# A change to a kernel

A Trainium2 kernel in raw Bass. Each change is traced through the code before it is run; then its result is given, and at the end why.

## The inputs

From the reference program:

~~~python
kernel_name = 'mk_gnn_resnorm_d4_gnn_r32_96f92c'
~~~

The reference program's inputs, by name, type and shape:

~~~text
x: float32 [50000, 128]
src: int32 [25000]
dst: int32 [25000]
edge_attr_128: float32 [25000, 128]
L0_gnn_W: float32 [128, 128]
L0_gnn_b: float32 [128]
L0_gnn_gamma: float32 [128]
L0_gnn_beta: float32 [128]
L1_gnn_weight: float32 [128, 128]
L1_gnn_bias: float32 [128]
L2_gnn_Wq: float32 [128, 128]
L2_gnn_bq: float32 [128]
L2_gnn_Wk: float32 [128, 128]
L2_gnn_bk: float32 [128]
L2_gnn_Wv: float32 [128, 128]
L2_gnn_bv: float32 [128]
L2_gnn_Wo: float32 [128, 128]
L2_gnn_bo: float32 [128]
L2_gnn_Wc: float32 [128, 8]
L2_gnn_bc: float32 [8]
L2_gnn_W1: float32 [128, 512]
L2_gnn_b1: float32 [512]
L2_gnn_W2: float32 [512, 128]
L2_gnn_b2: float32 [128]
L2_gnn_g1: float32 [128]
L2_gnn_be1: float32 [128]
L2_gnn_g2: float32 [128]
L2_gnn_be2: float32 [128]
L3_gnn_W: float32 [128, 128]
L3_gnn_b: float32 [128]
L3_gnn_alpha: float32 []
L3_gnn_gamma: float32 [128]
L3_gnn_beta: float32 [128]
~~~

## The kernel

This version passes the check below. Parts that the changes do not touch are left out, as marked.

~~~python
from contextlib import ExitStack
import concourse.bass as bass
from concourse import mybir
F32 = mybir.dt.float32
BF16 = mybir.dt.bfloat16
FP16 = mybir.dt.float16
I32 = mybir.dt.int32
ALU = mybir.AluOpType
ACT = mybir.ActivationFunctionType
AX = mybir.AxisListType
P = 128
D = 128
N = 50000
E = 25000
NH = 8
HD = D // NH
T = 200
EP = T * P
SC = 4
RE = P - 2
ET = T * RE
TB = 100
GT = 4
EG = T // GT
NJ = 8
NG = N // (P * NJ)
TAILP = (N - NG * P * NJ) // NJ
NCOL = (NG + 1) * NJ
PAD_ID = (NG + 1) * P * NJ - 1
EPS = 1e-5
BIG = 1.0e30
FAR = 1 << 20
def after(n, k=1):
    return n * k + k
class Ctx:
    def __init__(self, nc, stack):
        self.nc, self.stack = nc, stack
        self.sems = []
        self.dram = {}
    def sb(self, stack, name, shape, dt=F32):
        return stack.enter_context(self.nc.sbuf_tensor(name, shape, dt))
    def ps(self, stack, name, shape, dt=F32):
        return stack.enter_context(self.nc.psum_tensor(name, shape, dt))
    def sem(self, stack, name):
        return stack.enter_context(self.nc.semaphore(name))
def clear_semaphores(nc, sems):
    with nc.Block() as block:
        @block.gpsimd
        def _(pool):
            for s in sems:
                pool.sem_clear(s)
def fill(k, eng, table, rows, filled):
    for n in range(NG + 1):
        eng.dma_start(node_rows(table, n, tail(n)), rows[0:tail(n), :, :]).then_inc(filled, 16)
# ... lines 55 to 57 left out
        rows = k.sb(st, "ids_rows_i", [TB, 2, 2, P], I32)
        rows_f = k.sb(st, "ids_rows_f", [TB, 2, 2, P])
        low = k.sb(st, "ids_low_i", [TB, 2, 2, P], I32)
# ... lines 61 to 66 left out
        loaded = k.sem(st, "ids_loaded")
        step = k.sem(st, "ids_step")
        turned = k.sem(st, "ids_turned")
# ... lines 70 to 110 left out
            def _(pe):
                pe.wait_ge(step, 3)
                for a in range(2):
                    for b in range(2):
                        nc.tensor.transpose(pt[:, a, 0, b * TB:(b + 1) * TB], rows_f[:, a, b, :], k.ident[0:TB, 0:TB])
                        last = nc.tensor.transpose(pt[:, a, 1, b * TB:(b + 1) * TB], low_f[:, a, b, :],
                                                   k.ident[0:TB, 0:TB])
                last.then_inc(turned, 1)
# ... lines 119 to 127 left out
        step = k.sem(st, "cst_step")
        with nc.Block() as block:
            @block.gpsimd
            def _(pool):
                nc.gpsimd.iota(it[:, :], pattern=[[1, P]], base=0, channel_multiplier=0).then_inc(made, 1)
                nc.gpsimd.iota(ih[:, :], pattern=[[1, NCOL]], base=0, channel_multiplier=0).then_inc(made, 1)
                nc.gpsimd.iota(ip[:, :], pattern=[[0, 1]], base=0, channel_multiplier=1).then_inc(made, 1)
# ... lines 135 to 163 left out
        scan = k.sb(st, "cnt_scan", [P, NCOL])
        count = k.sb(st, "cnt_count", [P, NCOL])
# ... lines 166 to 170 left out
        whole = k.sb(st, "cnt_whole", [P, NCOL])
# ... lines 172 to 174 left out
        step = k.sem(st, "cnt_step")
# ... lines 176 to 180 left out
            def _(sp):
                for table in (k.agg, k.x3):
                    fill(k, sp, table, k.zeros[:, :].rearrange("p (j d) -> p j d", j=NJ), filled)
                sp.wait_ge(filled, 32 * (NG + 1))
# ... lines 185 to 223 left out
            def _(act):
                act.wait_ge(step, 3)
                nc.scalar.activation(root[:, :], k.degree[:, :], ACT.Sqrt).then_inc(rooted, 1)
# ... lines 227 to 268 left out
        turned = k.ps(st, "rank_turned", [P, 4, P])
# ... lines 270 to 460 left out
        cols = k.sb(st, tag + "_cols", [P, 4, T])
        same = k.sb(st, tag + "_same", [P, T])
        pt = k.ps(st, tag + "_pt", [P, 4, 512])
        s = {x: k.sem(st, f"{tag}_{x}") for x in ("loaded", "stored", "step", "turned", "shifted")}
# ... lines 465 to 486 left out
                        nc.vector.tensor_copy(row3[:, :, c, :], row4[:, :, :, c]).then_inc(s["step"], 1)
                    dve.wait_ge(s["turned"], 1)
                    for c in range(3):
                        nc.vector.tensor_copy(cols[:, c, :], pt[:, c, 0:T]).then_inc(s["step"], 1)
                    dve.wait_ge(s["step"], 7)
                    nc.vector.tensor_copy(order.id_col[:, :], cols[:, 0, :]).then_inc(s["step"], 1)
                    nc.vector.tensor_copy(order.eid[:, :], cols[:, 2, :]).then_inc(s["step"], 1)
# ... lines 494 to 496 left out
                nc.vector.tensor_copy(cols[:, 3, :], pt[:, 3, 0:T]).then_inc(s["step"], 1)
# ... lines 498 to 509 left out
                nc.vector.tensor_copy(order.last_idx[:, :], cols[:, 3, :]).then_inc(s["step"], 1)
# ... lines 511 to 520 left out
                    pe.sem_inc(s["turned"], 1)
# ... lines 522 to 526 left out
SS = 3
def segment_sum_phase(k, order, table, width, index, dest, tag, weigh, project=None, bias=None,
                      beside=None):
# ... lines 530 to 532 left out
        rows = k.sb(st, tag + "_rows", [P, SS, GT, width])
# ... lines 534 to 549 left out
        got, put = k.gathered, k.scattered
# ... lines 551 to 557 left out
        sems = list(s.values())
# ... lines 559 to 712 left out
    def __init__(self, id_row, id_col, prev_col, last_idx, payload=None, eid=None):
        self.id_row, self.id_col, self.prev_col, self.last_idx = id_row, id_col, prev_col, last_idx
        self.payload, self.eid = payload, eid
class Chain:
    def __init__(self, eng, sem, steps):
        self.eng, self.sem, self.steps = eng, sem, steps
    def begin(self, n):
        self.n, self.count = n, 0
    def link(self, ins):
        self.count += 1
        ins.then_inc(self.sem, 1)
        self.eng.wait_ge(self.sem, self.n * self.steps + self.count)
# ... lines 725 to 744 left out
def node_rows(table, n, p, width=D):
    at = slice(n * P * NJ, n * P * NJ + p * NJ) if isinstance(n, int) else bass.ds(n * (P * NJ), P * NJ)
    return table[at, :].rearrange("(p j) d -> p j d", p=p)
def tail(n):
    return P if n < NG else TAILP
class Linear:
    def __init__(self, k, st, tag, weight, bias=None, cols=NJ, out=None, spare=None):
        self.k, self.weight, self.bias, self.cols = k, weight, bias, cols
        banks = cols // 4
        self.turned_ps = spare or [k.ps(st, f"{tag}_tps{b}", [P, 4, P]) for b in range(banks)]
        self.out = out or [k.ps(st, f"{tag}_out{b}", [P, 4, D]) for b in range(banks)]
        self.turned_sb = k.sb(st, f"{tag}_tsb", [P, cols, P])
        self.turned = k.sem(st, tag + "_turned")
        self.copied = k.sem(st, tag + "_copied")
        self.made = k.sem(st, tag + "_made")
        self.free = k.sem(st, tag + "_free")
        self.sems = [self.turned, self.copied, self.made, self.free]
# ... lines 762 to 789 left out
    def __init__(self, k, st, tag, cols=NJ, eps=EPS, factor=1.0, slots=2, floor=None):
        self.k, self.cols, self.eps, self.factor, self.floor = k, cols, eps, factor, floor
        self.stats = k.sb(st, tag + "_stats", [P, slots, cols, 6])
        self.mean, self.gap, self.var, self.root, self.scale, self.shift = (
            k.sb(st, f"{tag}_{x}", [P, slots, cols]) for x in ("mean", "gap", "var", "root", "scale", "shift"))
        self.bias = k.sb(st, tag + "_bias", [P, 1])
# ... lines 796 to 798 left out
        self.shifted = k.sem(st, tag + "_shifted")
        self.steps = k.sem(st, tag + "_steps")
        self.set = k.sem(st, tag + "_set")
        self.sems = [self.seen, self.rooted, self.scaled, self.shifted, self.steps, self.set]
# ... lines 803 to 823 left out
    def square_root(self, act, n, u, p):
        act.wait_ge(self.seen, n + 1)
        act.wait_ge(self.set, 1)
        if self.floor is not None:
            self.k.nc.scalar.activation(self.root[0:p, u, :], self.var[0:p, u, :], ACT.Sqrt).then_inc(self.rooted, 1)
            return
        self.k.nc.scalar.activation(self.root[0:p, u, :], self.var[0:p, u, :], ACT.Sqrt, bias=self.bias[0:p, 0:1],
                                    scale=self.factor / D).then_inc(self.rooted, 1)
# ... lines 832 to 853 left out
        def keep(name, shape, dt=F32):
# ... lines 855 to 865 left out
        def passing(name, shape, dt=F32):
# ... lines 867 to 872 left out
        self.ps = k.ps(inner, "pre_ps", [P, 512])
        self.w_ps = k.ps(inner, "pre_w_ps", [P, 512])
        self.loaded, self.step, self.made, self.exp = (k.sem(inner, "pre_" + x) for x in ("loaded", "step", "made", "exp"))
        self.sems = [self.loaded, self.step, self.made, self.exp]
# ... lines 877 to 898 left out
    def tensor(self, n):
        k, pe = self.k, self.k.nc.tensor
        if n == 14:
            pe.wait_ge(self.loaded, self.all_in)
            pe.matmul(self.ps[0:3, 0:3 * D], self.be1[:, :], self.w[:, :, :].rearrange("p i d -> p (i d)"), start=True,
                      stop=True)
            pe.transpose(self.w_ps[:, 0:D], self.mean_w[:, :], k.ident[:, :]).then_inc(self.made, 1)
    def scalar(self):
        self.k.nc.scalar.wait_ge(self.loaded, self.all_in)
        self.k.nc.scalar.activation(self.k.mean_mix[:, 1:2], self.k.mean_mix[:, 0:1], ACT.Exp, scale=-1.0)\
            .then_inc(self.exp, 1)
# ... lines 910 to 1001 left out
            def _(pool):
                send_payloads(k, pool, s["used"])
# ... lines 1004 to 1055 left out
            def _(act):
                ready.scalar()
                act.wait_ge(s["pstep"], 4)
                nc.scalar.activation(work[:, 0, :], vb[:, 0:D], ACT.Sqrt, bias=k.eps[:, 0:1]).then_inc(s["astep"], 1)
# ... lines 1060 to 1085 left out
def split_biases(k, st, tag, biases, parts=None):
# ... lines 1087 to 1091 left out
        step = k.sem(inner, tag + "_step")
# ... lines 1093 to 1118 left out
CS = 4
# ... lines 1120 to 1143 left out
        norm = Norm(k, st, "cap_norm", eps=EPS / 4, slots=CS)
# ... lines 1145 to 1148 left out
        own = k.sb(st, "cap_own", [P, SC, GT, D])
# ... lines 1150 to 1342 left out
    def __init__(self, k, st):
        self.id_col = k.sb(st, "w_id", [P, T])
        self.own, self.far, self.last = (k.sb(st, "w_" + x, [P, T], I32) for x in ("own", "far", "last"))
# ... lines 1346 to 1351 left out
        cols = k.sb(st, "wo_cols", [P, 3, T])
# ... lines 1353 to 1356 left out
        ends = k.sb(st, "wo_ends", [P, 2, T])
# ... lines 1358 to 1366 left out
            def _(sp):
                for rows, first in ((row4, 0), (next4, 1)):
                    sp.dma_start(rows[:, :, :, :], k.sorted4[first:first + ET, :]
                                 .rearrange("(b r e) c -> r b e c", b=2, e=RE)).then_inc(s["loaded"], 16)
# ... lines 1371 to 1386 left out
                v.tensor_copy(row3[:, :, 2, 0:RE], next4[:, :, :, 0]).then_inc(s["rows"], 1)
# ... lines 1388 to 1439 left out
RT = 2 * GT
RU = T // RT
RF = 3
# ... lines 1443 to 1447 left out
def routing_phase(k, wide, steps):
    nc = k.nc
    with ExitStack() as st:
        def sb(name, shape, dt=F32):
            return k.sb(st, "ro_" + name, shape, dt)
        mask = sb("mask", [P, RF, RT, RE])
        far = sb("far", [P, RF, RT, D])
        both = sb("both", [P, RF, RT, D])
# ... lines 1456 to 1458 left out
        dots, logs, inv, score, weight = (sb(x, [P, 2, RT * NH]) for x in ("dots", "logs", "inv", "score", "weight"))
# ... lines 1460 to 1464 left out
        end_ps = k.ps(st, "ro_end", [P, RT, D])
# ... lines 1466 to 1473 left out
        sems = list(s.values())
# ... lines 1475 to 1481 left out
        own, sent = y, far
# ... lines 1483 to 1499 left out
        with nc.Block() as block:
# ... lines 1501 to 1587 left out
                def values(step):
                    def stage(n):
                        g, u = (step - 1) * RU + n, ((step - 1) * RU + n) % RF
                        pool.wait_ge(s[f"both_in{u}"], nth(g))
                        pool.wait_ge(s["weighed"], RU + g + 1)
                        pool.wait_ge(s["summed"], g + 1)
                        nc.gpsimd.tensor_tensor(by_head(k.vals[real, n * RT:(n + 1) * RT, :]),
                                                by_head(both[real, u, :, :]), per_head(weight[real, n % 2, :], RE),
                                                ALU.mult).then_inc(s["valued"], 1)
                    return stage
# ... lines 1598 to 1612 left out
            def _(dve):
# ... lines 1614 to 1616 left out
                def first_scores(n):
# ... lines 1618 to 1627 left out
                    ids = wide.id_col[:, n * RT:(n + 1) * RT].unsqueeze(2).broadcast_to([P, RT, RE])
# ... lines 1629 to 1651 left out
                def project(step):
# ... lines 1653 to 1686 left out
            def _(act):
                nc.scalar.preload_act_table_set("natural_log_exp_and_others")
                def first_weights(n):
# ... lines 1690 to 1693 left out
                    nc.scalar.activation(weight[:, w, :], dots[:, w, :], ACT.Exp).then_inc(s["weighed"], 1)
                def copy_ends(step):
                    def stage(n):
# ... lines 1697 to 1699 left out
                        nc.scalar.activation(end_out[:, :, :], end_ps[0:2, :, :], ACT.Copy).then_inc(s["end_copied"], 1)
# ... lines 1701 to 1707 left out
                def squares(step):
                    def stage(n):
# ... lines 1710 to 1715 left out
                        nc.scalar.activation(y[real, w, :, :], acc[w][real, :, :], ACT.Copy).then_inc(s["copied"], 1)
# ... lines 1717 to 1735 left out
                def weigh(step):
                    def stage(n):
# ... lines 1738 to 1740 left out
                        nc.scalar.activation(weight[real, w, :], score[real, w, :], ACT.Exp).then_inc(s["weighed"], 1)
# ... lines 1742 to 1790 left out
        clear_semaphores(nc, sems)
CH = 16
CT = 13
CE = CT * P
CW = T // CT
# ... lines 1796 to 1802 stand in the diff
        rows = k.sb(st, "sc_rows", [P, SC, C, 2 * D])
        attr = k.sb(st, "sc_attr", [P, 2, GT, D])
        xin = k.sb(st, "sc_xin", [P, 2, C, D])
# ... lines 1806 to 1811 left out
        dots = k.sb(st, "sc_dots", [P, GT, NH])
        norm = Norm(k, st, "sc_norm", cols=C, eps=EPS * EPS, factor=1.0 + EPS)
        t_ps = [k.ps(st, f"sc_t{b}", [P, GT, P]) for b in range(3)]
        out_ps = [k.ps(st, f"sc_o{b}", [P, GT, D]) for b in range(3)]
        attr_ps = k.ps(st, "sc_attr_ps", [P, 512])
# ... lines 1817 to 1822 stand in the diff
        full = E // (GT * P)
        assert full % 2 == 0 and full + 2 == EG
        def run(*stages):
            pipeline(EG, *((lambda g, f=f: f(g, g // 2, g % 2, P), lag) for f, lag in stages))
        with nc.Block() as block:
            @block.sync
            def _(sp):
                edge_attr = k.a["edge_attr_128"]
                def load(g, i, u, p):
                    sp.wait_ge(s["attr_free"], g + 1)
                    if not isinstance(g, int) or g < full:
                        at = slice(g * (GT * P), (g + 1) * (GT * P)) if isinstance(g, int) else bass.ds(g * (GT * P), GT * P)
                        sp.dma_start(attr[:, u, :, :], edge_attr[at, :].rearrange("(t p) d -> p t d", p=P))\
                          .then_inc(s[f"attr{u}"], 16)
                    elif g == full:
                        at, left = full * GT * P, E - full * GT * P
# ... lines 1839 to 1843 left out
                    else:
                        sp.sem_inc(s[f"attr{u}"], 16)
                def put(g, i, u, p):
                    sp.wait_ge(s["value"], g + 2)
                    at = slice(g * (GT * P), (g + 1) * (GT * P)) if isinstance(g, int) else bass.ds(g * (GT * P), GT * P)
                    sp.dma_start(k.values[at, 0:D].rearrange("(t p) d -> p t d", p=P), value[:, u, :, :])\
                      .then_inc(s[f"value_put{u}"], 16)
# ... lines 1851 to 1857 stand in the diff
            def _(pool):
                for g in range(EG):
# ... lines 1860 to 1869 left out
            def _(dve):
# ... lines 1871 to 1873 left out
                dve.sem_inc(s["scored"], 1)
# ... lines 1875 to 1881 left out
                def normalise(g, i, u, p):
                    norm.normalise(dve, g, u, P, xn[:, u, :, :], xin[:, u, :, :]).then_inc(s["normed"], 1)
                def score(g, i, u, p):
# ... lines 1885 to 1888 left out
                    nc.vector.tensor_reduce(dots[:, :, :], terms[:, :, :].rearrange("p t (h d) -> p t h d", h=NH),
                                            AX.X, ALU.add).then_inc(s["dots"], 1)
                    dve.wait_ge(s["dots"], g + 1)
                    nc.vector.tensor_tensor(k.scores[:, slice(g * GT, g * GT + GT) if isinstance(g, int) else bass.ds(g * GT, GT), :],
# ... lines 1893 to 1899 stand in the diff
                    act.wait_ge(s["turned"], g + 1)
                    act.wait_ge(s["made"], g + 1)
                    for b in range(2):
                        nc.scalar.activation(x_t[:, b * GT:(b + 1) * GT, :], t_ps[b][:, :, :], ACT.Copy)
                    nc.scalar.activation(attr_t[:, :, :], t_ps[2][:, :, :], ACT.Copy).then_inc(s["copied"], 1)
                def values(g, i, u, p):
                    act.wait_ge(s["made"], g + 2)
                    act.wait_ge(s["scored"], g + 1)
                    nc.scalar.activation(query[:, :, :], out_ps[0][:, :, :], ACT.Copy).then_inc(s["query"], 1)
                    act.wait_ge(s[f"value_put{u}"], i * 16 + 16)
# ... lines 1910 to 1916 stand in the diff
                pe.sem_inc(s["attr_free"], 2)
                def turn(g, i, u, p):
                    pe.wait_ge(s["normed"], g + 1)
                    pe.wait_ge(s["copied"], g + 1)
                    pe.wait_ge(s[f"attr{u}"], i * 16 + 16)
                    for j in range(C):
                        nc.tensor.transpose(t_ps[j // GT][:, j % GT, :], xn[:, u, j, :], k.ident[:, :])
# ... lines 1924 to 1927 left out
                    pe.sem_inc(s["attr_free"], 1)
                def project(g, i, u, p):
                    pe.wait_ge(s["copied"], g + 2)
# ... lines 1931 to 1937 left out
                    add_bias(attr_ps[:, 0:GT * NH], k.bc_parts)
                    for j in range(GT):
                        mm = nc.tensor.matmul(attr_ps[:, j * NH:(j + 1) * NH], attr_t[:, j, :], k.wc[:, :],
                                              start=False, stop=j == GT - 1, skip_group_check=True)
                    mm.then_inc(s["made"], 1)
# ... lines 1943 to 2119 stand in the diff
        self.k = k
        def sb(name, shape):
            return k.sb(st, "si_" + name, shape)
        self.b2 = k.b2
        self.both = sb("both", [P, 2, NJ, 2 * D])
        self.xin, self.x2, self.rest = (sb(x, [P, 2, NJ, D]) for x in ("xin", "x2", "rest"))
        self.norm = Norm(k, st, "si_norm")
        names = ["ready0", "ready1", "added", "x2_made", "rest_made", "x2_put0", "x2_put1", "rest_put0", "rest_put1"]
        self.s = {x: k.sem(st, "si_" + x) for x in names}
        self.sems = list(self.s.values()) + self.norm.sems
# ... lines 2130 to 2133 left out
    def load(self, n):
        s, sp, u = self.s, self.k.nc.sync, n % 2
# ... lines 2136 to 2139 left out
        sp.dma_start(self.both[0:tail(n), u, :, :], node_rows(self.k.layer1, n, tail(n), 2 * D))\
          .then_inc(s[f"ready{u}"], 16)
    def store(self, n):
        s, sp, u = self.s, self.k.nc.sync, n % 2
# ... lines 2144 to 2146 left out
        sp.dma_start(node_rows(self.k.x2, n, tail(n)), self.x2[0:tail(n), u, :, :]).then_inc(s[f"x2_put{u}"], 16)
        sp.wait_ge(s["rest_made"], n + 1)
        sp.dma_start(node_rows(self.k.rest, n, tail(n)), self.rest[0:tail(n), u, :, :]).then_inc(s[f"rest_put{u}"], 16)
    def close_sync(self, sp):
        for what in ("x2_put", "rest_put"):
            sp.wait_ge(self.s[what + "0"], 16 * (NG // 2 + 1))
            sp.wait_ge(self.s[what + "1"], 16 * (NG // 2))
    def open_vector(self, dve):
        self.norm.prepare(dve)
    def add(self, n):
# ... lines 2157 to 2159 left out
        dve.wait_ge(s[f"ready{u}"], n // 2 * 16 + 16)
# ... lines 2161 to 2184 left out
    def normalise(self, n):
# ... lines 2186 to 2191 left out
        self.norm.normalise_on_act(act, n, u, p, self.x2[:, u, :, :], self.xin[:, u, :, :]).then_inc(s["x2_made"], 1)
    def open_tensor(self, pe):
        pass
TL = 3
XS = 4
def transformer_phase(k, by_src):
# ... lines 2198 to 2200 left out
    with ExitStack() as st:
        def sb(name, shape):
            return k.sb(st, "tf_" + name, shape)
        w1, w2, b1, g2, be2 = k.w1, k.w2, k.b1, k.g2, k.be2
        x2, msum, rest = (sb(x, [P, TL, NJ, D]) for x in ("x2", "msum", "rest"))
# ... lines 2206 to 2230 left out
        with nc.Block() as block:
            @block.sync
            def _(sp):
                def load(n):
# ... lines 2235 to 2248 left out
                sp.dma_start(last_id[:, :], by_src.id_row[0:EP].rearrange("(r g e) -> r g e", r=1, e=GT * P)[:, :, GT * P - 1],
                             allow_slow_non_contiguous=True).then_inc(s["last_in"], 16)
# ... lines 2251 to 2276 left out
            def _(dve):
# ... lines 2278 to 2290 left out
                def first(n):
# ... lines 2292 to 2383 left out
        clear_semaphores(nc, [x for norm in norms for x in norm.sems] + list(s.values()))
class OwnPart:
    def __init__(self, k, st):
        nc, a = k.nc, k.a
        self.k = k
        def sb(name, shape):
            return k.sb(st, "op_" + name, shape)
        self.w_t, self.bias, self.beta = k.mean_wt, k.mean_bias, k.mean_beta
        self.gamma, self.mix, self.floor = k.mean_gamma, k.mean_mix, k.mean_floor
        self.x3, self.part, self.own, self.shifted = (sb(x, [P, 2, NJ, D]) for x in ("x3", "part", "own", "shifted"))
# ... lines 2394 to 2399 left out
        self.sems = list(self.s.values()) + self.conv.sems
# ... lines 2401 to 2405 left out
        s, sp, u = self.s, self.k.nc.sync, n % 2
# ... lines 2407 to 2414 left out
        s, sp, u = self.s, self.k.nc.sync, n % 2
# ... lines 2416 to 2422 left out
    def close_sync(self, sp):
        for what in ("own_put", "shift_put"):
            sp.wait_ge(self.s[what + "0"], 16 * (NG // 2 + 1))
            sp.wait_ge(self.s[what + "1"], 16 * (NG // 2))
# ... lines 2427 to 2475 left out
ML = 3
def mean_layer_phase(k, own_part, out):
    nc = k.nc
    with ExitStack() as st:
        def sb(name, shape):
            return k.sb(st, "ml_" + name, shape)
        agg, own, shifted = (sb(x, [P, ML, NJ, D]) for x in ("agg", "own", "shifted"))
# ... lines 2483 to 2490 left out
        with nc.Block() as block:
            @block.sync
            def _(sp):
                def load(tile, table, what, free):
# ... lines 2495 to 2546 left out
            def _(act):
                act.sem_inc(conv.copied, 1)
                def normalise(n):
# ... lines 2550 to 2563 left out
            def _(pe):
                pe.sem_inc(conv.made, 1)
                def turn(n):
                    pe.wait_ge(s[f"agg_in{n % ML}"], nth(n))
                    conv.turn(pe, n, tail(n), agg[:, n % ML, :, :])
                pipeline(NG + 1, (turn, 0), (lambda n: conv.product(pe, n, tail(n)), 0))
        clear_semaphores(nc, [x for norm in norms for x in norm.sems] + conv.sems + list(s.values()))
ROUTING_STEPS = 4
def build(nc, a, out):
# ... lines 2573 to 2575 left out
    with ExitStack() as st:
# ... lines 2577 to 2581 left out
        k.dst_row = nc.dram_tensor("dst_row", (EP + 1,), F32, kind="Internal").ap()
        k.sorted4 = nc.dram_tensor("sorted4", (EP, 4), I32, kind="Internal").ap()
        k.sorted_row = nc.dram_tensor("sorted_row", (EP + 1,), F32, kind="Internal").ap()
        k.agg = nc.dram_tensor("agg", (N, D), F32, kind="Internal").ap()
# ... lines 2586 to 2589 left out
        k.far = nc.dram_tensor("far", (RU, P, RT * D), F32, kind="Internal").ap()
        k.both = nc.dram_tensor("both", (RU, P, RT * D), F32, kind="Internal").ap()
        k.values = nc.dram_tensor("values", (EP, D + NH), F32, kind="Internal").ap()
        k.msum = nc.dram_tensor("msum", (N, D), F32, kind="Internal").ap()
# ... lines 2594 to 2596 left out
        k.own = nc.dram_tensor("own", (N, D), F32, kind="Internal").ap()
        k.shifted = nc.dram_tensor("shifted", (N, D), F32, kind="Internal").ap()
        k.x2 = nc.dram_tensor("x2", (N, D), F32, kind="Internal").ap()
        k.rest = nc.dram_tensor("rest", (N, D), F32, kind="Internal").ap()
# ... lines 2601 to 2607 left out
        k.zeros = k.sb(st, "zeros", [P, NJ * D])
# ... lines 2609 to 2612 left out
        k.ident = k.sb(st, "ident", [P, P])
# ... lines 2614 to 2620 left out
        by_dst = Order(k.dst_row, k.id_col[:, 0, 1, :], k.sb(st, "d_prev", [P, T]), k.sb(st, "d_last", [P, T], I32))
        by_src = Order(k.sorted_row, k.sb(st, "s_id", [P, T]), k.sb(st, "s_prev", [P, T]),
                       k.sb(st, "s_last", [P, T], I32), k.sorted4, k.sb(st, "s_eid", [P, T], I32))
        ready = Prepared(k, st)
# ... lines 2625 to 2627 left out
        k.before = k.sb(early, "before", [P, P])
        k.earlier = k.sb(early, "earlier", [P, P])
# ... lines 2630 to 2647 left out
        with ExitStack() as routing:
            k.end_mask = k.sb(routing, "end_mask", [P, T, 2])
            k.handed = k.sb(routing, "handed", [TB, 2, 2, T])
            wide = Wide(k, routing)
            wide_order_phase(k, wide)
            capsules_phase(k, wide)
# ... lines 2654 to 2661 stand in the diff
                rows[:, :, D:D + NH].unsqueeze(3).broadcast_to([P, GT, NH, HD]), ALU.mult)
        with ExitStack() as second:
            second_input = SecondInput(k, second)
            segment_sum_phase(k, by_src, k.values, D + NH, by_src.eid, k.msum, "msg", by_head, k.wo[:, :],
# ... lines 2666 to 2668 left out
        with ExitStack() as meaning:
# ... lines 2670 to 2690 left out
~~~

## The check

Each version is built for the chip and then run in the instruction-level simulator with its race detector on. The run must end, and the outputs must be finite and agree with the reference within bounds. A version can fail by a data race, a semaphore race, a deadlock, NaN or inf, wrong values, a read of memory that it has not written, or a refusal by the build. The simulator fills memory that was never written with NaN and refuses most reads of bytes that still belong to an earlier tile.

## Change 1, to the kernel above

~~~diff
--- before.py
+++ after.py
@@ -1796,7 +1796,7 @@
 CR = T - CW * CT
 assert CW == CH - 1
 Q = NH * CH
-def scores_phase(k, o):
+def scores_phase(k, o, ends):
     nc = k.nc
     C = 2 * GT
     with ExitStack() as st:
@@ -1817,6 +1817,7 @@
         names = ["attr0", "attr1", "attr_tail", "attr_free", "added", "normed", "turned", "copied",
                  "made", "query", "value", "value_put0", "value_put1", "product", "dots", "scored", "cleared"]
         s = {x: k.sem(st, "sc_" + x) for x in names}
+        ends.begin(st)
         in0 = list(k.gather_base)
         for u in range(SC):
             k.gather_base[u] += (EG + SC - 1 - u) // SC * 32 * GT
@@ -1851,7 +1852,8 @@
                 sp.wait_ge(s["cleared"], 1)
                 for u in range(2):
                     sp.sem_inc(s[f"value_put{u}"], 16)
-                run((load, 0), (put, 3))
+                run((load, 0), (put, 3), (lambda g, i, u, p: ends.sync(g), 0))
+                ends.close_sync()
                 for u in range(2):
                     sp.wait_ge(s[f"value_put{u}"], 16 * (EG // 2) + 16)
             @block.gpsimd
@@ -1893,7 +1895,7 @@
                                             dots[:, :, :],
                                             attr_ps[:, 0:GT * NH].rearrange("p (t h) -> p t h", h=NH),
                                             ALU.add).then_inc(s["scored"], 1)
-                run((normalise, 1), (score, 2), (add, 0))
+                run((normalise, 1), (score, 2), (add, 0), (lambda g, i, u, p: ends.vector(g), 0))
             @block.scalar
             def _(act):
                 def copy(g, i, u, p):
@@ -1910,7 +1912,8 @@
                     nc.scalar.activation(value[:, u, :, :], out_ps[2][:, :, :], ACT.Copy).then_inc(s["value"], 1)
                 act.sem_inc(s["copied"], 1)
                 act.sem_inc(s["value"], 1)
-                run((values, 2), (copy, 1), (lambda g, i, u, p: norm.square_root(act, g, u, p), 0))
+                run((values, 2), (copy, 1), (lambda g, i, u, p: norm.square_root(act, g, u, p), 0),
+                    (lambda g, i, u, p: ends.scalar(g), 0))
             @block.tensor
             def _(pe):
                 pe.sem_inc(s["made"], 1)
@@ -1943,177 +1946,217 @@
                 def add_bias(out, parts):
                     nc.tensor.matmul(out, k.ones_bias[:, :], parts[:, :, :].rearrange("r t d -> r (t d)"), start=True,
                                      stop=False, skip_group_check=True)
-                run((turn, 1), (project, 1))
-        clear_semaphores(nc, norm.sems + list(s.values()))
-def softmax_phase(k, o):
+                run((turn, 1), (project, 1), (lambda g, i, u, p: ends.tensor(g), 0))
+        clear_semaphores(nc, norm.sems + list(s.values()) + ends.sems)
+class EdgeEnds:
+    def __init__(self, k, st, o):
+        def sb(name, shape):
+            return k.sb(st, "ee_" + name, shape)
+        self.k, self.o = k, o
+        self.ids, self.flags = sb("ids", [Q, CE + 2]), sb("flags", [Q, 6])
+        self.keep, self.gate, self.edge, self.far = (sb(x, [Q, 2, CE]) for x in ("keep", "gate", "edge", "far"))
+        self.row, self.row_far = sb("row", [1, 4, Q]), sb("row_far", [1, 4, Q])
+        self.low = sb("low", [Q, 1])
+    def begin(self, st):
+        k = self.k
+        self.bo_rows = k.sb(st, "ee_bo_rows", [P, NJ, D])
+        self.row_ps = k.ps(st, "ee_row_ps", [P, 4, Q])
+        self.s = {x: k.sem(st, "ee_" + x) for x in ("set", "loaded", "kept", "flagged", "rows", "placed", "edged", "bo_in",
+                                                    "msum_filled")}
+        self.sems = list(self.s.values())
+    def sync(self, n):
+        k, s, o, ids = self.k, self.s, self.o, self.ids
+        sp = k.nc.sync
+        if n < NJ:
+            sp.dma_start(self.bo_rows[:, n, :], k.a["L2_gnn_bo"].partition_broadcast(P)).then_inc(s["bo_in"], 16)
+        if 2 <= n < 2 + NH:
+            if n == 2:
+                sp.wait_ge(s["set"], 1)
+            q = (n - 2) * CH
+            whole = o.id_row[0:CW * CE].rearrange("(c e) -> c e", c=CW)
+            sp.dma_start(ids[q:q + CW, 1:CE + 1], whole).then_inc(s["loaded"], 16)
+            sp.dma_start(ids[q + CW:q + CH, 1:CR * P + 1], o.id_row[CW * CE:EP].rearrange("(c e) -> c e", c=1))\
+              .then_inc(s["loaded"], 16)
+            sp.dma_start(ids[q:q + CW, CE + 1:CE + 2], o.id_row[1:CW * CE + 1].rearrange("(c e) -> c e", c=CW)
+                         [:, CE - 1:CE], allow_slow_non_contiguous=True).then_inc(s["loaded"], 16)
+            sp.dma_start(ids[q + 1:q + CH, 0:1], whole[:, CE - 1:CE], allow_slow_non_contiguous=True)\
+              .then_inc(s["loaded"], 16)
+        if n == 12:
+            sp.wait_ge(s["bo_in"], 16 * NJ)
+        for b in (2 * (n - 12), 2 * (n - 12) + 1):
+            if 0 <= b <= NG:
+                sp.dma_start(node_rows(k.msum, b, tail(b)), self.bo_rows[0:tail(b), :, :]).then_inc(s["msum_filled"], 16)
+    def close_sync(self):
+        self.k.nc.sync.wait_ge(self.s["msum_filled"], 16 * (NG + 1))
+    def vector(self, n):
+        s, v, ids, keep, flags, row = self.s, self.k.nc.vector, self.ids, self.keep, self.flags, self.row
+        own = ids[:, 1:CE + 1]
+        if n == 0:
+            v.memset(self.low[:, :], -BIG)
+            v.memset(ids[:, :], -7.0).then_inc(s["set"], 1)
+        if n == 14:
+            v.wait_ge(s["loaded"], 16 * 4 * NH)
+            v.tensor_tensor(keep[:, 0, :], own, ids[:, 0:CE], ALU.is_equal).then_inc(s["kept"], 1)
+            v.tensor_tensor(flags[:, 2:3], ids[:, 1:2], ids[:, CE:CE + 1], ALU.is_equal).then_inc(s["flagged"], 1)
+        if n == 15:
+            v.tensor_tensor(keep[:, 1, :], own, ids[:, 2:CE + 2], ALU.is_equal).then_inc(s["kept"], 1)
+            v.wait_ge(s["kept"], 2)
+            v.tensor_copy(flags[:, 0:1], keep[:, 0, 0:1]).then_inc(s["flagged"], 1)
+            v.tensor_copy(flags[:, 1:2], keep[:, 1, CE - 1:CE]).then_inc(s["flagged"], 1)
+            v.wait_ge(s["flagged"], 3)
+            v.tensor_tensor(flags[:, 3:4], flags[:, 0:1], flags[:, 2:3], ALU.mult).then_inc(s["flagged"], 1)
+            v.tensor_tensor(flags[:, 4:5], flags[:, 1:2], flags[:, 2:3], ALU.mult).then_inc(s["flagged"], 1)
+            v.wait_ge(s["flagged"], 5)
+            v.memset(keep[:, 0, 0:1], 0.0).then_inc(s["kept"], 1)
+            v.memset(keep[:, 1, CE - 1:CE], 0.0).then_inc(s["kept"], 1)
+        if n == 18:
+            v.wait_ge(s["rows"], 1)
+            v.tensor_copy(row[:, :, :], self.row_ps[0:1, :, :]).then_inc(s["placed"], 1)
+            v.wait_ge(s["placed"], 1)
+            heads = row[:, :, :].rearrange("p a (h c) -> p a h c", c=CH)
+            v.memset(heads[:, 0, :, 0], 0.0).then_inc(s["placed"], 1)
+            v.memset(heads[:, 1, :, CH - 1], 0.0).then_inc(s["placed"], 1)
+            v.memset(heads[:, 2, :, 0], 0.0).then_inc(s["placed"], 1)
+            v.memset(heads[:, 3, :, CH - 1], 0.0).then_inc(s["placed"], 1)
+            v.wait_ge(s["placed"], 5)
+            v.tensor_scalar(self.row_far[:, :, :], row[:, :, :], BIG, -BIG, ALU.mult, ALU.add)
+        if n in (20, 22):
+            d = (n - 20) // 2
+            v.tensor_scalar(self.edge[:, d, :], own, ids[:, (CE if d else 1):(CE + 1 if d else 2)], None,
+                            ALU.is_equal).then_inc(s["edged"], 1)
+    def scalar(self, n):
+        s, act = self.s, self.k.nc.scalar
+        if n in (24, 26):
+            d = (n - 24) // 2
+            act.wait_ge(s["kept"], 4)
+            act.activation(self.gate[:, d, :], self.keep[:, d, :], ACT.Identity, bias=self.low[:, 0:1], scale=BIG)
+        if n in (28, 30):
+            d = (n - 28) // 2
+            act.wait_ge(s["edged"], d + 1)
+            act.activation(self.far[:, d, :], self.edge[:, d, :], ACT.Identity, bias=self.low[:, 0:1], scale=BIG)
+    def tensor(self, n):
+        if n == 16:
+            self.k.nc.tensor.wait_ge(self.s["flagged"], 5)
+            for a, f in enumerate((0, 1, 3, 4)):
+                ins = self.k.nc.tensor.transpose(self.row_ps[0:1, a, :], self.flags[:, f:f + 1], self.k.ident[0:Q, 0:Q])
+            ins.then_inc(self.s["rows"], 1)
+PARTS = ((0, 3), (3, 6), (6, 9), (9, CT))
+def softmax_phase(k, ends):
     nc = k.nc
     with ExitStack() as st:
         def sb(name, shape, dt=F32):
             return k.sb(st, "sm_" + name, shape, dt)
-        bo_rows = sb("bo_rows", [P, NJ, D])
         packed = sb("packed", [P, CT, Q])
-        ids = sb("ids", [Q, CE + 2])
-        keep = sb("keep", [Q, 2, CE])
-        gate = sb("gate", [Q, CE])
-        edge = sb("edge", [Q, CE])
         score = sb("score", [Q, CE])
         p = sb("p", [Q, CE])
         run = sb("run", [Q, 2, CE])
-        flags = sb("flags", [Q, 6])
-        row = sb("row", [1, 6, Q])
-        line = sb("line", [1, 4, Q])
-        col = sb("col", [Q, 2])
-        t_ps = k.ps(st, "sm_t_ps", [P, 4, P])
-        row_ps = k.ps(st, "sm_row_ps", [P, 4, Q])
-        end_ps = k.ps(st, "sm_end_ps", [P, 512])
-        col_ps = k.ps(st, "sm_col_ps", [P, 512])
-        back_ps = k.ps(st, "sm_back_ps", [P, 4, Q])
-        s = {x: k.sem(st, "sm_" + x) for x in ("loaded", "set", "step", "packed", "turned", "copied", "rows", "ends",
-                                               "cols", "exp", "back", "unpacked", "put", "bo_loaded", "msum_filled")}
+        line = sb("line", [1, 2, 2, Q])
+        handed = sb("handed", [1, 2, Q])
+        col = sb("col", [Q, 2, 2])
+        warm = sb("warm", [Q, 1])
+        t_ps = [k.ps(st, f"sm_t_ps{b}", [P, 512]) for b in range(4)]
+        end_ps = [k.ps(st, f"sm_end_ps{d}", [P, 512]) for d in range(2)]
+        col_ps = [k.ps(st, f"sm_col_ps{d}", [P, 512]) for d in range(2)]
+        s = {x: k.sem(st, "sm_" + x) for x in ("packed", "turned", "copied", "step", "swept", "ended", "handed", "turned_back",
+                                               "exp", "shifted", "probs", "back", "unpacked", "put")}
+        keep, gate, edge, far, row, row_far = ends.keep, ends.gate, ends.edge, ends.far, ends.row, ends.row_far
+        tiles = k.scores[:, 0:CW * CT, :].rearrange("p (c k) h -> p k h c", c=CW)
         with nc.Block() as block:
             @block.sync
             def _(sp):
-                sp.wait_ge(s["set"], 1)
-                for h in range(NH):
-                    q = h * CH
-                    whole = o.id_row[0:CW * CE].rearrange("(c e) -> c e", c=CW)
-                    sp.dma_start(ids[q:q + CW, 1:CE + 1], whole).then_inc(s["loaded"], 16)
-                    sp.dma_start(ids[q + CW:q + CH, 1:CR * P + 1], o.id_row[CW * CE:EP].rearrange("(c e) -> c e", c=1))\
-                      .then_inc(s["loaded"], 16)
-                    sp.dma_start(ids[q:q + CW, CE + 1:CE + 2], o.id_row[1:CW * CE + 1].rearrange("(c e) -> c e", c=CW)
-                                 [:, CE - 1:CE], allow_slow_non_contiguous=True).then_inc(s["loaded"], 16)
-                    sp.dma_start(ids[q + 1:q + CH, 0:1], whole[:, CE - 1:CE], allow_slow_non_contiguous=True)\
-                      .then_inc(s["loaded"], 16)
-                sp.wait_ge(s["unpacked"], 1)
-                sp.dma_start(k.values[:, D:D + NH].rearrange("(t p) h -> p t h", p=P), k.scores[:, :, :])\
-                  .then_inc(s["put"], 16)
-                sp.wait_ge(s["put"], 16)
-                sp.wait_ge(s["msum_filled"], 16 * (NG + 1))
+                for kt in range(CT):
+                    sp.wait_ge(s["unpacked"], kt + 1)
+                    sp.dma_start(k.values[0:CW * CE, D:D + NH].rearrange("(c k p) h -> p k c h", k=CT, p=P)[:, kt, :, :],
+                                 k.scores[:, 0:CW * CT, :].rearrange("p (c k) h -> p k c h", k=CT)[:, kt, :, :])\
+                      .then_inc(s["put"], 16)
+                    if kt == CR:
+                        sp.dma_start(k.values[CW * CE:EP, D:D + NH].rearrange("(k p) h -> p k h", p=P),
+                                     k.scores[:, CW * CT:T, :]).then_inc(s["put"], 16)
+                sp.wait_ge(s["put"], 16 * (CT + 1))
             @block.vector
             def _(dve):
                 v = nc.vector
                 c = Chain(dve, s["step"], 0)
                 c.begin(0)
-                v.memset(ids[:, :], -7.0).then_inc(s["set"], 1)
                 chunks = packed[:, :, :].rearrange("p k (h c) -> p k h c", c=CH)
                 v.memset(chunks[:, CR:CT, :, CW], 0.0)
                 for ch in range(CH):
                     wide = CT if ch < CW else CR
                     ins = v.tensor_copy(chunks[:, 0:wide, :, ch], k.scores[:, ch * CT:ch * CT + wide, :])
                 ins.then_inc(s["packed"], 1)
+                c.link(v.memset(handed[:, :, :], -BIG))
                 for kt in range(CT):
                     dve.wait_ge(s["turned"], kt + 1)
-                    v.tensor_copy(score[:, kt * P:(kt + 1) * P], t_ps[0:Q, kt % 4, :]).then_inc(s["copied"], 1)
+                    v.tensor_copy(score[:, kt * P:(kt + 1) * P], t_ps[kt % 4][0:Q, 0:P]).then_inc(s["copied"], 1)
                 dve.wait_ge(s["copied"], CT)
-                dve.wait_ge(s["loaded"], 16 * 4 * NH)
-                own = ids[:, 1:CE + 1]
-                v.tensor_tensor(keep[:, 0, :], own, ids[:, 0:CE], ALU.is_equal)
-                c.link(v.tensor_tensor(keep[:, 1, :], own, ids[:, 2:CE + 2], ALU.is_equal))
-                v.tensor_copy(flags[:, 0:1], keep[:, 0, 0:1])
-                v.tensor_copy(flags[:, 1:2], keep[:, 1, CE - 1:CE])
-                c.link(v.tensor_tensor(flags[:, 2:3], ids[:, 1:2], ids[:, CE:CE + 1], ALU.is_equal))
-                v.tensor_tensor(flags[:, 3:4], flags[:, 0:1], flags[:, 2:3], ALU.mult)
-                c.link(v.tensor_tensor(flags[:, 4:5], flags[:, 1:2], flags[:, 2:3], ALU.mult))
-                v.memset(keep[:, 0, 0:1], 0.0)
-                c.link(v.memset(keep[:, 1, CE - 1:CE], 0.0))
-                dve.wait_ge(s["rows"], 1)
-                c.link(v.tensor_copy(row[:, 0:4, :], row_ps[0:1, :, :]))
-                heads = row[:, 0:4, :].rearrange("p a (h c) -> p a h c", c=CH)
-                v.memset(heads[:, 0, :, 0], 0.0)
-                v.memset(heads[:, 1, :, CH - 1], 0.0)
-                v.memset(heads[:, 2, :, 0], 0.0)
-                c.link(v.memset(heads[:, 3, :, CH - 1], 0.0))
-                def scan(d, data, additive, out):
-                    def way(ap):
+                def both_ways(turn, data, gates, rows, first, ops):
+                    def way(ap, d):
                         return ap[:, ::-1] if d else ap
-                    c.link(v.tensor_scalar(edge[:, :], own, ids[:, (CE if d else 1):(CE + 1 if d else 2)], None,
-                                           ALU.is_equal))
-                    if additive:
-                        c.link(v.tensor_copy(line[:, 0:2, :], row[:, (1 if d else 0):4:2, :]))
-                        c.link(v.tensor_tensor_scan(way(out), way(keep[:, d, :]), way(data), 0.0, ALU.mult, ALU.add))
-                    else:
-                        c.link(v.tensor_scalar(edge[:, :], edge[:, :], BIG, -BIG, ALU.mult, ALU.add))
-                        c.link(v.tensor_scalar(gate[:, :], keep[:, d, :], BIG, -BIG, ALU.mult, ALU.add))
-                        c.link(v.tensor_scalar(line[:, 0:2, :], row[:, (1 if d else 0):4:2, :], BIG, -BIG, ALU.mult,
-                                               ALU.add))
-                        c.link(v.tensor_tensor_scan(way(out), way(gate[:, :]), way(data), -BIG, ALU.add, ALU.max))
-                    scan.count += 1
-                    c.link(v.tensor_copy(col[:, 0:1], out[:, 0:1] if d else out[:, CE - 1:CE]))
-                    scan.ready.append(c.count)
-                    dve.wait_ge(s["ends"], scan.count)
-                    c.link(v.tensor_copy(line[:, 2, :], end_ps[0:1, 0:Q]))
-                    ops = (ALU.mult, ALU.add) if additive else (ALU.add, ALU.max)
-                    c.link(v.tensor_tensor_scan(way(line[:, 3, :]), way(line[:, 1, :]), way(line[:, 2, :]),
-                                                0.0 if additive else -BIG, *ops))
-                    c.link(v.memset(line[:, 2, :], 0.0))
-                    shift = (line[:, 2, 0:Q - 1], line[:, 3, 1:Q], line[:, 0, 0:Q - 1]) if d else \
-                        (line[:, 2, 1:Q], line[:, 3, 0:Q - 1], line[:, 0, 1:Q])
-                    if not additive:
-                        c.link(v.memset(line[:, 2, :], -BIG))
-                    c.link(v.tensor_tensor(*shift, ops[0]))
-                    scan.lines.append(c.count)
-                    dve.wait_ge(s["cols"], scan.count)
-                    c.link(v.tensor_copy(col[:, 1:2], col_ps[0:Q, 0:1]))
-                    if additive:
-                        c.link(v.scalar_tensor_tensor(out, edge[:, :], col[:, 1:2], out, ALU.mult, ALU.add))
-                    else:
-                        c.link(v.scalar_tensor_tensor(out, edge[:, :], col[:, 1:2], out, ALU.add, ALU.max))
-                scan.count, scan.ready, scan.lines = 0, [], []
-                scan(0, score[:, :], False, run[:, 0, :])
-                scan(1, score[:, :], False, run[:, 1, :])
+                    for d in range(2):
+                        c.link(v.tensor_tensor_scan(way(run[:, d, :], d), way(gates[:, d, :], d), way(data, d), first, *ops))
+                        v.tensor_copy(col[:, d, 0:1], run[:, d, 0:1] if d else run[:, d, CE - 1:CE]).then_inc(s["swept"], 1)
+                    for d in range(2):
+                        dve.wait_ge(s["ended"], 2 * turn + d + 1)
+                        c.link(v.tensor_copy(line[:, d, 0, :], end_ps[d][0:1, 0:Q]))
+                        c.link(v.tensor_tensor_scan(way(line[:, d, 1, :], d), way(rows[:, 2 + d, :], d),
+                                                    way(line[:, d, 0, :], d), first, *ops))
+                        shift = (handed[:, 1, 0:Q - 1], line[:, 1, 1, 1:Q], rows[:, 1, 0:Q - 1]) if d else \
+                            (handed[:, 0, 1:Q], line[:, 0, 1, 0:Q - 1], rows[:, 0, 1:Q])
+                        v.tensor_tensor(*shift, ops[0]).then_inc(s["handed"], 1)
+                    for d in range(2):
+                        dve.wait_ge(s["turned_back"], 2 * turn + d + 1)
+                        c.link(v.tensor_copy(col[:, d, 1:2], col_ps[d][0:Q, 0:1]))
+                both_ways(0, score[:, :], gate, row_far, -BIG, (ALU.add, ALU.max))
+                for d in range(2):
+                    ins = v.scalar_tensor_tensor(run[:, d, :], far[:, d, :], col[:, d, 1:2], run[:, d, :], ALU.add, ALU.max)
+                c.link(v.memset(handed[:, :, :], 0.0))
                 c.link(v.tensor_tensor(run[:, 0, :], run[:, 0, :], run[:, 1, :], ALU.max))
-                c.link(v.tensor_tensor(score[:, :], score[:, :], run[:, 0, :], ALU.subtract))
-                softmax_phase.shifted = c.count
+                v.tensor_tensor(score[:, :], score[:, :], run[:, 0, :], ALU.subtract).then_inc(s["shifted"], 1)
                 dve.wait_ge(s["exp"], 1)
-                scan(0, p[:, :], True, run[:, 0, :])
-                scan(1, p[:, :], True, run[:, 1, :])
-                c.link(v.tensor_tensor(run[:, 0, :], run[:, 0, :], run[:, 1, :], ALU.add))
-                c.link(v.tensor_tensor(run[:, 0, :], run[:, 0, :], p[:, :], ALU.subtract))
-                c.link(v.reciprocal(run[:, 1, :], run[:, 0, :]))
-                c.link(v.tensor_tensor(p[:, :], p[:, :], run[:, 1, :], ALU.mult))
-                softmax_phase.probs = c.count
-                softmax_phase.ready, softmax_phase.lines = scan.ready, scan.lines
-                scores = k.scores[:, 0:CW * CT, :].rearrange("p (c k) h -> p k h c", c=CW)
-                for kt in range(CT):
-                    dve.wait_ge(s["back"], kt + 1)
-                    back = back_ps[:, kt % 4, :].rearrange("p (h c) -> p h c", c=CH)
-                    if kt < CR:
-                        v.tensor_copy(k.scores[:, CW * CT + kt, :], back[:, :, CW])
-                    ins = v.tensor_copy(scores[:, kt, :, :], back[:, :, 0:CW])
-                    ins.then_inc(s["copied"], 1)
-                dve.wait_ge(s["copied"], 2 * CT)
-                dve.sem_inc(s["unpacked"], 1)
+                both_ways(1, p[:, :], keep, row, 0.0, (ALU.mult, ALU.add))
+                for d in range(2):
+                    ins = v.scalar_tensor_tensor(run[:, d, :], edge[:, d, :], col[:, d, 1:2], run[:, d, :], ALU.mult, ALU.add)
+                c.link(ins)
+                for a, b in PARTS:
+                    at = slice(a * P, b * P)
+                    c.link(v.tensor_tensor(run[:, 0, at], run[:, 0, at], run[:, 1, at], ALU.add))
+                    c.link(v.tensor_tensor(run[:, 0, at], run[:, 0, at], p[:, at], ALU.subtract))
+                    c.link(v.reciprocal(run[:, 1, at], run[:, 0, at]))
+                    v.tensor_tensor(p[:, at], p[:, at], run[:, 1, at], ALU.mult).then_inc(s["probs"], 1)
             @block.scalar
             def _(act):
-                for j in range(NJ):
-                    act.dma_start(bo_rows[:, j, :], k.a["L2_gnn_bo"].partition_broadcast(P)).then_inc(s["bo_loaded"], 16)
-                act.wait_ge(s["bo_loaded"], 16 * NJ)
-                fill(k, act, k.msum, bo_rows, s["msum_filled"])
-                act.wait_ge(s["step"], softmax_phase.shifted)
+                nc.scalar.activation(warm[:, :], k.zeros[0:Q, 0:1], ACT.Exp)
+                act.wait_ge(s["shifted"], 1)
                 nc.scalar.activation(p[:, :], score[:, :], ACT.Exp).then_inc(s["exp"], 1)
+                for kt in range(CT):
+                    act.wait_ge(s["back"], kt + 1)
+                    back = t_ps[kt % 4][:, 0:Q].rearrange("p (h c) -> p h c", c=CH)
+                    if kt < CR:
+                        nc.scalar.activation(k.scores[:, CW * CT + kt, :], back[:, :, CW], ACT.Copy)
+                    nc.scalar.activation(tiles[:, kt, :, :], back[:, :, 0:CW], ACT.Copy).then_inc(s["unpacked"], 1)
             @block.tensor
             def _(pe):
                 pe.wait_ge(s["packed"], 1)
                 for kt in range(CT):
-                    if kt >= 1:
-                        pe.wait_ge(s["copied"], kt)
-                    nc.tensor.transpose(t_ps[0:Q, kt % 4, :], packed[:, kt, :], k.ident[:, :])\
+                    if kt >= 4:
+                        pe.wait_ge(s["copied"], kt - 3)
+                    nc.tensor.transpose(t_ps[kt % 4][0:Q, 0:P], packed[:, kt, :], k.ident[:, :])\
                         .then_inc(s["turned"], 1)
-                pe.wait_ge(s["step"], 3)
-                for a, f in enumerate((0, 1, 3, 4)):
-                    ins = nc.tensor.transpose(row_ps[0:1, a, :], flags[:, f:f + 1], k.ident[0:Q, 0:Q])
-                ins.then_inc(s["rows"], 1)
-                for n in range(4):
-                    pe.wait_ge(s["step"], softmax_phase.ready[n])
-                    nc.tensor.transpose(end_ps[0:1, 0:Q], col[:, 0:1], k.ident[0:Q, 0:Q]).then_inc(s["ends"], 1)
-                    pe.wait_ge(s["step"], softmax_phase.lines[n])
-                    nc.tensor.transpose(col_ps[0:Q, 0:1], line[:, 2, :], k.ident[0:1, 0:1]).then_inc(s["cols"], 1)
-                pe.wait_ge(s["step"], softmax_phase.probs)
-                for kt in range(CT):
-                    if kt >= 1:
-                        pe.wait_ge(s["copied"], CT + kt)
-                    nc.tensor.transpose(back_ps[:, kt % 4, :], p[:, kt * P:(kt + 1) * P], k.ident[0:Q, 0:Q])\
-                        .then_inc(s["back"], 1)
+                for turn in range(2):
+                    for d in range(2):
+                        pe.wait_ge(s["swept"], 2 * turn + d + 1)
+                        nc.tensor.transpose(end_ps[d][0:1, 0:Q], col[:, d, 0:1], k.ident[0:Q, 0:Q]).then_inc(s["ended"], 1)
+                    for d in range(2):
+                        pe.wait_ge(s["handed"], 2 * turn + d + 1)
+                        nc.tensor.transpose(col_ps[d][0:Q, 0:1], handed[:, d, :], k.ident[0:1, 0:1])\
+                            .then_inc(s["turned_back"], 1)
+                for m, (a, b) in enumerate(PARTS):
+                    pe.wait_ge(s["probs"], m + 1)
+                    for kt in range(a, b):
+                        if kt >= 4:
+                            pe.wait_ge(s["unpacked"], kt - 3)
+                        nc.tensor.transpose(t_ps[kt % 4][:, 0:Q], p[:, kt * P:(kt + 1) * P], k.ident[0:Q, 0:Q])\
+                            .then_inc(s["back"], 1)
         clear_semaphores(nc, list(s.values()))
 class SecondInput:
     def __init__(self, k, st):
@@ -2654,8 +2697,10 @@
             k.vals = k.sb(routing, "vals", [P, T, D])
             routing_phase(k, wide, ROUTING_STEPS)
         k.scores = k.sb(st, "scores", [P, T, NH])
-        scores_phase(k, by_dst)
-        softmax_phase(k, by_dst)
+        with ExitStack() as scoring:
+            ends = EdgeEnds(k, scoring, by_dst)
+            scores_phase(k, by_dst, ends)
+            softmax_phase(k, ends)
         def by_head(dve, out, rows, g):
             return nc.vector.tensor_tensor(
                 out.rearrange("p t (h d) -> p t h d", h=NH), rows[:, :, 0:D].rearrange("p t (h d) -> p t h d", h=NH),
~~~

### Trace

1. The diff, hunk by hunk.
- `scores_phase` takes `ends`. `ends.begin(st)` adds `bo_rows` (4 KiB per partition), PSUM tile `row_ps` and nine semaphores.
- Sync: `ends.sync(g)` at lag 0, then `close_sync`.
- Vector, scalar, tensor: `ends.vector`, `ends.scalar` and `ends.tensor` at lag 0. The clear list gains `ends.sems`.
- New `EdgeEnds`: `ids`, `flags`, `keep`, `gate`, `edge`, `far`, `row`, `row_far`, `low`.
- `softmax_phase` is rewritten: `t_ps` is four tiles, `end_ps` and `col_ps` two each. Both directions are interleaved, the unpack moves to ScalarE, and the store is split per `kt`.
- `build` opens a `scoring` stack around both phases.

2. Constants: T=200, CT=13, CE=1664, CW=15, CR=5, CH=16, Q=128, EG=50, NG=48.

3. PSUM. Scores: 3 `t_ps` + 3 `out_ps` + `attr_ps` + `row_ps` (4·128·4 = 2048 bytes) = 8 banks. Softmax: 4+2+2 = 8. Both fit exactly.

4. SBUF. The ends hold 6664 + 4·13312 + 2·2048 plus small tiles, about 64 KB. The scores phase has `rows` 32 KiB, `xin` 8 KiB, `attr` 4 KiB, `bo_rows` 4 KiB and some hidden tiles. The closed routing stack held `vals` at 102400 bytes plus at least three 12 KB tiles beside the same persistent data but for `k.scores` (6400 bytes). The exact total cannot be formed; nothing printed approaches the limit.

5. Sync trips. n=0..7 issue eight bias loads. n=2 waits `set` >= 1, raised by vector's n=0 memset of `ids`. n=2..9 issue 4 loads each, 32 in all, matching `16 * 4 * NH` = 512. n=12 waits `bo_in` 128. n=12..36 fill b=0..48 (b=49 is skipped), giving 49 fills, matching `16 * (NG + 1)`. Every wait is for a full total, so no partial DMA count can satisfy it.

6. Does a step-number wait close a cycle? Vector at 14 needs sync step 9. Sync there waits `attr_free` >= 10 (two initial plus turns 0..7) and, in `put(6)`, `value` >= 8, that is `values(6)` at scalar step 8. Neither needs vector step 14. PE at 16 needs `flagged` 5, set by vector 15. Vector 18 needs `rows` from PE 16, whose `turn(15)` needs vector step 16. Each dependency of `ends` on another engine points to an earlier step. The `pipeline` body is not printed; the `n == 14` test in `Prepared.tensor` is the same style of integer test.

7. Vector hazards in `EdgeEnds`. `keep` 0 and 1 each raise `kept`, and `wait_ge(s["kept"], 2)` precedes the edge copies. `flagged` reaches 3 before the products and 5 before the memsets of the `keep` edges, so those overwrites follow the reads. At 18, `placed` 1 orders the copy before the four memsets and 5 orders them before `row_far`.

8. Scalar: `kept` >= 4 covers both edge memsets before `gate`. `low` has no increment, but it precedes incremented instructions on the vector queue, which the Trainium skill describes as strict FIFO. That bias is a [Q,1] fp32 pointer. fma(1, BIG, -BIG) is 0 and fma(0, BIG, -BIG) is -BIG, with BIG rounded alike on both sides, so this equals the old `tensor_scalar`. `far` waits `edged` d+1. `edge` compares `own` to column 1 or CE, as before.

9. Do `row_far`, `gate` and `far`, which raise nothing, reach softmax safely? Later incremented instructions on their queues follow (`scored`, `value`), then the block ends and a clearing block runs. `k.scores` crosses the same boundary. The body of `Block` is not printed.

10. `msum` fill: `bo_rows` lives in the scores stack, and `close_sync` waits 784 before it is released. The removed scalar fill took only its own waits with it.

11. Softmax, forward transposes. kt=0..3 go to four fresh banks. kt=4 waits `copied` >= 1, and kt=12 waits >= 9, so tile 8 has been read out of bank 0. Reader and writer sit in different banks, so no bank collision arises. `copied` 13 precedes the scans.

12. `both_ways`, turn 0. Each scan is linked, then its `col` copy raises `swept` (1, 2). PE writes `end_ps[0]` and `end_ps[1]` and raises `ended`. Vector copies, scans the line under a link and raises `handed` (1, 2). PE then writes `col_ps[d]`. Vector reading `end_ps[1]` while PE writes `col_ps[0]` uses separate banks. PE blocks on `handed` only after both `ended`, so there is no cycle.

13. Values. The old code used `row[d:4:2]` as line 0 and 1; the new one uses `rows[:, d]` for the shift and `rows[:, 2 + d]` for the scan. `handed` starts at -BIG, its end slots stay so, and it becomes 0 before the sum turn. The meaning is unchanged.

14. Turn 1 reuse. Is the memset of `handed` too early? Vector has passed `turned_back` 2, so PE has read both. `col[:, d, 0:1]` is rewritten after `ended` 2. `end_ps` is rewritten at `swept` 3, behind vector's reads. `run` is overwritten after `exp`, which follows `shifted`, the last reader's increment.

15. The two `scalar_tensor_tensor` calls carry no increment. The linked memset behind them completes and is waited on before the max, so FIFO order plus that wait covers a same-engine read after write, the hazard for which the Trainium skill demands a semaphore. In turn 1 `c.link(ins)` does the same.

16. PARTS: 3+3+3+4 = 13 tiles, and `probs` counts 1..4. Each piece links add, subtract and reciprocal before the product. Part 2 touches other columns than those PE reads.

17. Way back. kt=0..3 reuse banks whose vector reads precede `probs`. kt=4 waits `unpacked` >= 1, raised by the second of two scalar reads of tile 0. PSUM reads are fp32 on ScalarE, and the output `tiles[:, kt]` is [128, 8, 15] from `back[:, :, 0:CW]`. Shapes match.

18. Stores. `kt` waits `unpacked` kt+1. The tail store at kt=5 follows `unpacked` 6, after tail columns 195..199 were written at kt 0..4. Rows 0:24960 plus 640 make 25600. 14 stores match `16 * (CT + 1)`. The store of kt and ScalarE's write of kt+1 touch interleaved but disjoint 32-byte pieces.

19. `warm` writes a tile nobody reads, from `k.zeros`, whose writing lines are hidden but which `fill` already read as zeros.

20. Weighing: no certain fault appears. The riskiest new access is the PE rewrite of `t_ps[kt % 4]` on the way back while ScalarE unpacks; `pe.wait_ge(s["unpacked"], kt - 3)` closes it. Residual risk lies in the hidden `pipeline` and the unformed space total. The forecast is a pass.

Verdict before the run: it passes the check (chance of passing: 84 in 100).

### Result

The version passed the check. It also gave the right result on a Trainium2 chip.

## Why change 1 passed

A near version failed with a data race:

~~~text
PsumBankConflict: PSUM bank conflict (core 0): DVE READ(sm_t_ps) and the earlier PE WRITE(sm_t_ps) both use PSUM bank 0, partitions 0-31, and nothing orders them: the earlier instruction is PE instruction #7038 and engine DVE is only synchronized with PE instructions through #7035.
Prior Instruction I-35529 :  PE Matmult out=[dt.float32@sm_t_ps_set+384:[[512, 128], [1, 128]]] in=[dt.float32@ident_set:[[128, 128], [1, 128]], dt.float32@sm_packed_set+384:[[1664, 128], [1, 128]]] start_tensor_calc=True stop_tensor_calc=True is_transpose=True tile_size=(128, 128) tile_position=(0, 0)  update:S[sm_turned]++1
[cut]
~~~

From that version to this one (the hunks that bear on the fault; 4 others are left out):

~~~diff
--- before.py
+++ after.py
@@ -2055,8 +2055,7 @@
         col = sb("col", [Q, 2, 2])
         warm = sb("warm", [Q, 1])
-        t_ps = k.ps(st, "sm_t_ps", [P, 4, P])
-        end_ps = k.ps(st, "sm_end_ps", [P, 4, Q])
-        col_ps = k.ps(st, "sm_col_ps", [P, 512])
-        back_ps = k.ps(st, "sm_back_ps", [P, 4, Q])
+        t_ps = [k.ps(st, f"sm_t_ps{b}", [P, 512]) for b in range(4)]
+        end_ps = [k.ps(st, f"sm_end_ps{d}", [P, 512]) for d in range(2)]
+        col_ps = [k.ps(st, f"sm_col_ps{d}", [P, 512]) for d in range(2)]
         s = {x: k.sem(st, "sm_" + x) for x in ("packed", "turned", "copied", "step", "swept", "ended", "handed", "turned_back",
                                                "exp", "shifted", "probs", "back", "unpacked", "put")}
@@ -2089,5 +2088,5 @@
                 for kt in range(CT):
                     dve.wait_ge(s["turned"], kt + 1)
-                    v.tensor_copy(score[:, kt * P:(kt + 1) * P], t_ps[0:Q, kt % 4, :]).then_inc(s["copied"], 1)
+                    v.tensor_copy(score[:, kt * P:(kt + 1) * P], t_ps[kt % 4][0:Q, 0:P]).then_inc(s["copied"], 1)
                 dve.wait_ge(s["copied"], CT)
                 def both_ways(turn, data, gates, rows, first, ops):
@@ -2142,13 +2141,13 @@
                     if kt >= 4:
                         pe.wait_ge(s["copied"], kt - 3)
-                    nc.tensor.transpose(t_ps[0:Q, kt % 4, :], packed[:, kt, :], k.ident[:, :])\
+                    nc.tensor.transpose(t_ps[kt % 4][0:Q, 0:P], packed[:, kt, :], k.ident[:, :])\
                         .then_inc(s["turned"], 1)
                 for turn in range(2):
                     for d in range(2):
                         pe.wait_ge(s["swept"], 2 * turn + d + 1)
-                        nc.tensor.transpose(end_ps[0:1, d, :], col[:, d, 0:1], k.ident[0:Q, 0:Q]).then_inc(s["ended"], 1)
+                        nc.tensor.transpose(end_ps[d][0:1, 0:Q], col[:, d, 0:1], k.ident[0:Q, 0:Q]).then_inc(s["ended"], 1)
                     for d in range(2):
                         pe.wait_ge(s["handed"], 2 * turn + d + 1)
-                        nc.tensor.transpose(col_ps[0:Q, d:d + 1], handed[:, d, :], k.ident[0:1, 0:1])\
+                        nc.tensor.transpose(col_ps[d][0:Q, 0:1], handed[:, d, :], k.ident[0:1, 0:1])\
                             .then_inc(s["turned_back"], 1)
                 for m, (a, b) in enumerate(PARTS):
~~~

The riskiest place is PE running up to four tiles ahead of the engine that empties PSUM. The rule, from the skill page on PSUM, is that two engines must not access one bank and 32-partition quadrant together; different columns do not help.

In the near version `t_ps` was one `[P, 4, P]` tile, exactly one 2 KiB bank, while PE waited only from `kt >= 4`. The message names the PE write at `sm_t_ps_set+384`, from `packed` +384, so kt=3. DVE was synchronized only through #7035, three before #7038, so it was likely reading tile 0 after `dve.wait_ge(s["turned"], kt + 1)` with kt=0. The columns are disjoint, the bank is the same.

Here `t_ps[kt % 4]` gives each tile its own full bank. PE returns to a bank only after `pe.wait_ge(s["copied"], kt - 3)`: kt=4 needs `copied` 1, which is tile 0's read. On the way back `pe.wait_ge(s["unpacked"], kt - 3)` does the same against ScalarE.

The kernel before the change kept one bank safe with `if kt >= 1` and `pe.wait_ge(s["copied"], kt)`, strict alternation. `end_ps` and `col_ps` are split per direction too; whether the near version would also conflict there or in `back_ps` is not shown, since its message stops earlier.

The trace in hindsight. The forecast was right. Step 11 decided it: "kt=4 waits `copied` >= 1, and kt=12 waits >= 9", with reader and writer in different banks; step 12 does the same for `end_ps` and `col_ps`, step 17 for the way back. The recounts hold: 8 banks in each phase, 49 fills, 784, 512, 14 stores.



Step 20 named the way back as riskiest; the near run stopped on the forward transposes. Steps 4, 6, 9 and 19 rested on left-out lines: the space total, the body of `pipeline`, the body of `Block` and the writer of `k.zeros`. The pass settles the space total, and shows no deadlock or reported race from the others.

To carry over. When a change lets PE run several PSUM tiles ahead of its reader, check that each tile in flight has its own bank (or quadrant), not just its own columns, and that the reuse wait counts the read of the tile last held in that bank.
